# A change to a kernel

A Trainium2 kernel in Tile for eight cores. Each change is traced through the code before it is run; then its result is given, and at the end why.

## The inputs

From the reference program:

~~~python
kernel_name = 'mk_prb_d1_jaxref_r2_63489b'
~~~

The reference program's inputs, by name, type and shape, before any split over the cores:

~~~text
L0_attn_x: bfloat16 [8, 1024, 512]
L0_attn_W_in: bfloat16 [512, 2048]
L0_attn_conv_w: bfloat16 [1024, 1, 4]
L0_attn_conv_b: bfloat16 [1024]
L0_attn_W_x: bfloat16 [1024, 33]
L0_attn_A_log: bfloat16 [1024, 16]
L0_attn_D_param: bfloat16 [1024]
L0_attn_dt_bias: bfloat16 [1024]
L0_attn_W_out: bfloat16 [1024, 512]
L0_ffn_w_gate: bfloat16 [1408, 512]
L0_ffn_w_up: bfloat16 [1408, 512]
L0_ffn_w_down: bfloat16 [512, 1408]
~~~

## The kernel

This version passes the check below.

~~~python
import bisect
import numpy as np
import concourse.bass as bass
from concourse import mybir
from concourse.libnrt import (
    PhysicalAddress,
    get_dma_mask_from_physical,
    logical_to_physical_core_id,
)
dt = mybir.dt
BF, F32, I32, U16 = dt.bfloat16, dt.float32, dt.int32, dt.uint16
AF = mybir.ActivationFunctionType
ALU = mybir.AluOpType
AX = mybir.AxisListType
GROUPS = [list(range(8))]
CORES = ("core_a", "core_b", "hbm")
MAGIC = 1.5 * 2.0**22
TIE = 1.0 - 2.0**-21
def input_shard_spec():
    return {
        "L0_attn_x": (CORES, None, None),
        "L0_ffn_w_gate": (CORES, None),
        "L0_ffn_w_up": (CORES, None),
        "L0_ffn_w_down": (CORES, None),
    }
def kernel(tc, ins, outs):
    nc = tc.nc
    out = outs[0]
    T, DM, DI, NS, NI = 1024, 512, 1024, 16, 1408
    KD = DI // 128
    KM = DM // 128
    TT = T // 128
    CH = 512
    CHUNKS = [(0, 512), (512, 384), (896, 128)]
    SG = 4
    JB = 88
    x_d = ins["L0_attn_x"]
    cD = nc.dram_tensor("c_rows", [NS, T], BF)
    zD = nc.dram_tensor("z_rows", [128, KD, T], BF)
    xcD = nc.dram_tensor("xc_rows", [128, KD, T], BF)
    ident_d = nc.inline_tensor(np.eye(128, dtype=np.float32), name="ident_f32")
    v, act, pool_e, pe, sp = nc.vector, nc.scalar, nc.gpsimd, nc.tensor, nc.sync
    with (
        tc.sbuf_pool(name="const", bufs=1) as cp,
        tc.psum_pool(name="ps", bufs=1) as pp,
    ):
        def bank(tag, dtype=F32, shape=None):
            bufs = {"g": 3, "bu": 3, "y": 2}[tag]
            if shape is None:
                shape = [128, 512] if dtype == F32 else [128, 1024]
            return pp.tile(shape, dtype, tag=tag, bufs=bufs, name="ps_" + tag)
        rot = [0]
        def anybank(dtype=F32, shape=None):
            rot[0] += 1
            return bank(["bu", "y", "bu", "y", "bu"][rot[0] % 5], dtype, shape)
        ident = cp.tile([128, 128], BF, name="ident")
        pool_e.dma_start(out=ident[:], in_=ident_d[:])
        ident32 = cp.tile([128, 128], F32, name="ident32")
        alog = cp.tile([128, KD * NS], BF, name="alog")
        act.dma_start(out=alog[:], in_=ins["L0_attn_A_log"].rearrange("(p k) s -> p (k s)", k=KD))
        Aneg = cp.tile([128, KD * NS], F32, name="Aneg")
        cb_b = cp.tile([128, KD], BF, name="cb_b")
        cbias = cp.tile([128, KD], F32, name="cbias")
        dp_b = cp.tile([128, KD], BF, name="dp_b")
        db_b = cp.tile([128, KD], BF, name="db_b")
        dbias = cp.tile([128, KD], F32, name="dbias")
        cw_b = cp.tile([128, KD, 4], BF, name="cw_b")
        wx = cp.tile([128, KD, 33], BF, name="wx")
        diagD = cp.tile([128, KD, 128], BF, name="diagD")
        state = cp.tile([128, KD * NS], BF, name="state")
        xqT = cp.tile([128, KM, T], BF, name="xqT")
        dtt = cp.tile([128, KD, T], BF, name="dtt")
        uT = cp.tile([128, TT, DI], BF, name="uT")
        uTv = uT[:].rearrange("p t (k q) -> p t k q", k=KD)
        Bt = cp.tile([128, TT, NS], BF, name="Bt")
        identr = cp.tile([128, 128, SG], BF, name="identr")
        pool_e.tensor_copy(identr[:], ident[:].unsqueeze(2).to_broadcast([128, 128, SG]))
        mine = cp.tile([128, 2112], BF, name="mine", tag="mine")
        dBs = {}
        def diag_b(ci, g, t):
            if t == 0:
                dBs[ci, g] = cp.tile([128, CH // 128, 128, SG], BF, name="dB", bufs=NS // SG)
            b = Bt[:, CHUNKS[ci][0] // 128 + t, g * SG : g * SG + SG]
            v.tensor_tensor(dBs[ci, g][:, t], identr[:], b.unsqueeze(1).to_broadcast([128, 128, SG]), ALU.mult)
        def load_c(c0, n, g):
            b = cp.tile([128, SG, CH], BF, name="cB", bufs=NS // SG)
            sp.dma_start(out=b[:, :, 0:n], in_=cD[g * SG : g * SG + SG, c0 : c0 + n].partition_broadcast(128))
            return b
        front_pool = tc.sbuf_pool(name="front", bufs=1, side="right")
        fp = front_pool.__enter__()
        if True:
            early_pool = tc.sbuf_pool(name="early", bufs=1)
            ep = early_pool.__enter__()
            xin = ep.tile([128, TT, DM], BF, name="xin")
            def load_x(h):
                sp.dma_start(
                    out=xin[:, 2 * h : 2 * h + 2, :],
                    in_=x_d[0, 256 * h : 256 * h + 256, :].rearrange("(a p) f -> p a f", p=128),
                )
            load_x(0)
            load_x(1)
            win_d = ins["L0_attn_W_in"].rearrange("(k p) n -> p k n", p=128)
            winx = fp.tile([128, KM, DI], BF, name="win")
            winz = fp.tile([128, KM, DI], BF, name="winz")
            sp.dma_start(out=winx[:], in_=win_d[:, :, 0:DI])
            sp.dma_start(out=cw_b[:], in_=ins["L0_attn_conv_w"].rearrange("(p k) o c -> p k (o c)", k=KD))
            sp.dma_start(out=cb_b[:], in_=ins["L0_attn_conv_b"].rearrange("(p k) -> p k", k=KD))
            sp.dma_start(out=db_b[:], in_=ins["L0_attn_dt_bias"].rearrange("(p k) -> p k", k=KD))
            sp.dma_start(out=dp_b[:], in_=ins["L0_attn_D_param"].rearrange("(p k) -> p k", k=KD))
            sp.dma_start(out=wx[:], in_=ins["L0_attn_W_x"].rearrange("(p k) s -> p k s", k=KD))
            load_x(2)
            load_x(3)
            sp.dma_start(out=ident32[:], in_=ident_d[:])
            wgu = ep.tile([88, 4, DM], BF, name="wgu")
            sp.dma_start(out=wgu[:, 0:2, :], in_=ins["L0_ffn_w_gate"].rearrange("(e p) f -> p e f", p=88))
            sp.dma_start(out=wgu[:, 2:4, :], in_=ins["L0_ffn_w_up"].rearrange("(e p) f -> p e f", p=88))
            wd = ep.tile([64, NI], BF, name="wd")
            sp.dma_start(out=wd[:], in_=ins["L0_ffn_w_down"][:, :])
            sp.dma_start(out=winz[:], in_=win_d[:, :, DI:])
            plan = []
            later = []
            TS = 46.5
            def ev(t, fn, *args):
                if t >= TS:
                    later.append((int((t - TS) / 1.25), fn, args))
                else:
                    plan.append((t, len(plan), fn, args))
            E = lambda slot: TS + 1.25 * slot + 0.1
            def sl(slot, fn, *args):
                later.append((slot, fn, args))
            xnT = fp.tile([128, KM, T], BF, name="xnT")
            stats = fp.tile([128, TT, 6], F32, name="stats")
            mv = fp.tile([128, TT, 2], F32, name="mv")
            rstd = fp.tile([128, TT], F32, name="rstd")
            nmr = fp.tile([128, TT], F32, name="nmr")
            eps = fp.tile([128, 1], F32, name="eps")
            halo = fp.tile([128, KD, 4], BF, name="halo")
            xcs = {}
            wxv = winx[:].rearrange("p m (q k) -> p m k q", k=KD)
            S = {}
            def ln_stats(t):
                v.bn_stats(stats[:, t, :], xin[:, t, :])
                v.bn_aggr(mv[:, t, :], stats[:, t, :])
            def ln_sqrt(hs):
                act.activation(rstd[:, hs], mv[:, hs, 1], AF.Sqrt, bias=eps[:])
            def ln_rec(hs):
                v.reciprocal(rstd[:, hs], rstd[:, hs])
                v.scalar_tensor_tensor(nmr[:, hs], mv[:, hs, 0], -1.0, rstd[:, hs], ALU.mult, ALU.mult)
            def ln_norm(t):
                xnb = S["xnb", t] = ep.tile([128, DM], BF, name="xnb", bufs=2)
                v.tensor_scalar(xnb[:], xin[:, t, :], rstd[:, t : t + 1], nmr[:, t : t + 1], ALU.mult, ALU.add)
            def ln_tr(t):
                tp = S["lt", t] = bank("g", BF, [128, KM, 128])
                for k in range(KM):
                    pe.transpose(tp[:, k, :], S["xnb", t][:, 128 * k : 128 * k + 128], ident[:])
                del S["xnb", t]
            def ln_ev(t):
                act.copy(xnT[:, :, 128 * t : 128 * t + 128], S.pop(("lt", t))[:])
            ev(0, v.memset, eps[:], 1e-5)
            for h in range(4):
                b = 11 + 1.5 * h + (3 if h > 1 else 0)
                hs = slice(2 * h, 2 * h + 2)
                for i in range(2):
                    ev(b + 0.7 * i, ln_stats, 2 * h + i)
                ev(b + 1.6, ln_sqrt, hs)
                ev(b + 2.1, ln_rec, hs)
                for i in range(2):
                    ev(b + 2.3 + 0.2 * i, ln_norm, 2 * h + i)
                    ev(b + 2.6 + 0.4 * i, ln_tr, 2 * h + i)
                    ev(b + 3.2 + 0.4 * i, ln_ev, 2 * h + i)
            def small():
                v.tensor_copy(cbias[:], cb_b[:])
                v.tensor_copy(dbias[:], db_b[:])
            def conv_w(k):
                cwd = S["cwd", k] = ep.tile([128, 4, 128], BF, name="cwd", bufs=8)
                pool_e.tensor_tensor(
                    cwd[:],
                    ident[:].unsqueeze(1).to_broadcast([128, 4, 128]),
                    cw_b[:, k].unsqueeze(2).to_broadcast([128, 4, 128]),
                    ALU.mult,
                )
            def xb_mm(k, c):
                if k == 0:
                    xcs[c] = fp.tile([128, KD, 512], BF, name="xc", bufs=1)
                ps = S["xb", k, c] = anybank() if c == 0 else bank("g")
                for m in range(KM):
                    pe.matmul(ps[:], wxv[:, m, k, :], xnT[:, m, 512 * c : 512 * c + 512], start=(m == 0), stop=(m == KM - 1))
            def xb_ev(k, c):
                xbp = S["xbp", k, c] = ep.tile([128, 516], BF, name="xbp", bufs=2)
                if c:
                    pool_e.tensor_copy(xbp[:, 0:4], halo[:, k, :])
                else:
                    pool_e.memset(xbp[:, 0:4], 0.0)
                act.copy(xbp[:, 4:516], S.pop(("xb", k, c))[:])
                if c == 0:
                    pool_e.tensor_copy(halo[:, k, :], xbp[:, 512:516])
            def xb_conv(k, c):
                ps2 = S["cv", k, c] = anybank() if c == 0 else bank("g")
                xbp, cwd = S.pop(("xbp", k, c)), S["cwd", k]
                for j in range(4):
                    pe.matmul(ps2[:], cwd[:, j, :], xbp[:, 1 + j : 513 + j], start=(j == 0), stop=(j == 3))
                if c:
                    del S["cwd", k]
            def xb_silu(k, c):
                act.activation(xcs[c][:, k, :], S.pop(("cv", k, c))[:], AF.Identity if c else AF.Silu, bias=cbias[:, k : k + 1])
            def xb_silu1(h):
                act.activation(xcs[1][:, 4 * h : 4 * h + 4, :], xcs[1][:, 4 * h : 4 * h + 4, :], AF.Silu)
            ev(16.0, small)
            X0, XK = 18.5, 2.4
            for k in range(KD):
                b = X0 + XK * k
                ev(13 + k, conv_w, k)
                ev(b, xb_mm, k, 0)
                ev(b + 1.2, xb_ev, k, 0)
                ev(b + 4.5, xb_conv, k, 0)
                ev(b + 5.7, xb_silu, k, 0)
                sl(11 + 2 * k, xb_mm, k, 1)
                sl(12 + 2 * k, xb_ev, k, 1)
                sl(14 + 2 * k, xb_conv, k, 1)
                sl(15 + 2 * k, xb_silu, k, 1)
            for h in range(2):
                sl(30, xb_silu1, h)
            def q_tiles(key, nb, P, tg, nbuf):
                S[key] = (
                    ep.tile([128, 32], F32, name=tg + "q_s", bufs=2)[0:P, 0:nb],
                    ep.tile([128, 32], F32, name=tg + "q_r", bufs=2)[0:P, 0:nb],
                    ep.tile([128, 512], F32, name=tg + "q_v", bufs=nbuf)[0:P, 0 : nb * 16],
                    ep.tile([128, 512], F32, name=tg + "q_m", bufs=nbuf)[0:P, 0 : nb * 16],
                )
            t3 = lambda a: a.rearrange("p (b j) -> p b j", j=16)
            over = lambda a: a.unsqueeze(2).to_broadcast([a.shape[0], a.shape[1], 16])
            def q_scale(key, src, i):
                scale, rinv, va, ma = S[key]
                if i == 0:
                    v.tensor_reduce(scale, t3(src()), axis=AX.X, op=ALU.max, apply_absolute_value=True)
                elif i == 1:
                    v.tensor_scalar(scale, scale, 1.0 / 6.0, 1e-12, ALU.mult, ALU.max)
                elif i == 2:
                    v.reciprocal(rinv, scale)
                else:
                    v.tensor_scalar(rinv, rinv, TIE, None, ALU.mult)
            def q_div(key, src, eng):
                scale, rinv, va, ma = S[key]
                eng.tensor_tensor(t3(va), t3(src()), over(rinv), ALU.mult)
            def q_magic(key, i):
                scale, rinv, va, ma = S[key]
                if i == 0:
                    v.tensor_scalar(ma.bitcast(I32), va.bitcast(I32), 0x7F800000, None, ALU.bitwise_and)
                else:
                    v.tensor_scalar(ma, ma, 1.0, MAGIC, ALU.max, ALU.mult)
            def q_round(key, dst, eng, i):
                scale, rinv, va, ma = S[key]
                if i < 2:
                    eng.tensor_tensor(va, va, ma, (ALU.add, ALU.subtract)[i])
                else:
                    eng.tensor_tensor(dst(), t3(va), over(scale), ALU.mult)
                    del S[key]
            def quant_steps(key, src, dst, eng):
                steps = [(q_scale, key, src, i) for i in range(4)] + [(q_div, key, src, eng)]
                return steps + [(q_magic, key, i) for i in range(2)] + [(q_round, key, dst, eng, i) for i in range(3)]
            mgu = mine[:, 0:1408].rearrange("p (k m j b) -> p k m j b", k=KM, m=2, j=16)
            wdq = ep.tile([64, 16, JB], BF, name="wdq")
            def wq(i):
                src = wgu[:, i, :] if i < 4 else wd[:, 512 * (i - 4) : min(512 * (i - 3), NI)]
                P, nb = (88, 32) if i < 4 else (64, min(32, JB - 32 * (i - 4)))
                if i < 4:
                    S["wgq", i] = ep.tile([88, DM], BF, name="wgq", bufs=2)
                    dst = t3(S["wgq", i][:])
                else:
                    dst = wdq[:, :, 32 * (i - 4) : 32 * (i - 4) + nb].rearrange("p j b -> p b j")
                key = ("wq", i)
                b, st = WQ[i]
                ev(b, q_tiles, key, nb, P, "w", 1)
                for j, f in enumerate(quant_steps(key, lambda: src, lambda: dst, v)):
                    ev(b + st * j, *f)
            def wq_tr(m):
                tp = S["wt", m] = bank("g", BF, [128, KM, 2, 88])
                for k in range(KM):
                    for e in range(2):
                        pe.transpose(tp[:, k, e, :], S["wgq", 2 * m + e][:, 128 * k : 128 * k + 128], ident[0:88, 0:88])
            def wq_ev(m):
                tp = S.pop(("wt", m))
                for k in range(KM):
                    v.tensor_copy(
                        mgu[:, k, m].rearrange("p j b -> p b j"),
                        tp[:, k].rearrange("p e q -> p (e q)").rearrange("p (b j) -> p b j", j=16),
                    )
            def wd_tr():
                tp = S["wdt"] = bank("g", BF, [128, 11, 64])
                wdqf = wdq[:].rearrange("p j b -> p (j b)")
                for q in range(11):
                    pe.transpose(tp[:, q, :], wdqf[:, 128 * q : 128 * q + 128], ident[0:64, 0:64])
            def wd_ev():
                v.tensor_copy(mine[:, 1408:2112].rearrange("p (q n) -> p q n", n=64), S.pop("wdt")[:])
            WQ = [(20.5, 0.7), (27.7, 0.75), (35.4, 0.75)] + [(E(1 + 10 * i), 1.25) for i in range(4)]
            for i in range(7):
                wq(i)
            for m in range(2):
                ev(WQ[2 * m + 1][0] + 10 * WQ[2 * m + 1][1], wq_tr, m)
                ev(WQ[2 * m + 1][0] + 10 * WQ[2 * m + 1][1] + 2, wq_ev, m)
            sl(42, wd_tr)
            sl(44, wd_ev)
            def xq_in(t):
                xnf = S["xnf", t] = ep.tile([128, DM], F32, name="xnf", bufs=2)
                act.activation(xnf[:], xin[:, t, :], AF.Identity, scale=rstd[:, t : t + 1], bias=nmr[:, t : t + 1])
                q_tiles(("xq", t), 32, 128, "x", 1)
                S["xqd", t] = ep.tile([128, DM], BF, name="xq", bufs=2)
            def xq_tr(t):
                tp = S["xt", t] = bank("g", BF, [128, KM, 128])
                for k in range(KM):
                    pe.transpose(tp[:, k, :], S["xqd", t][:, 128 * k : 128 * k + 128], ident[:])
                del S["xqd", t]
            def xq_ev(t):
                act.copy(xqT[:, :, 128 * t : 128 * t + 128], S.pop(("xt", t))[:])
            def xq(t, b, lead, st, mg, late):
                ev(b - lead, xq_in, t)
                pos = [b + st * o for o in (1, 2, 3, 4, 4.2, mg, mg + 1, mg + 1.1, mg + 1.2, mg + 1.3)]
                steps = quant_steps(("xq", t), lambda: S["xnf", t][:], lambda: t3(S["xqd", t][:]), pool_e)
                for p, f in zip(pos, steps):
                    ev(p, *f)
                ev(b + late, xq_tr, t)
                ev(b + late + 2.5, xq_ev, t)
            for t in range(TT):
                if t < 3:
                    xq(t, 28.0 + 6.5 * t, 5.0, 0.75, 10.0, 14.0)
                else:
                    xq(t, E((0, 7, 14, 20, 26)[t - 3] + 1), 2.5, 1.25, 8.5, 18.5)
            def wx_dt(c, k):
                if k == 0:
                    S["dt", c] = bank("g")
                pe.matmul(S["dt", c][:], wx[:, k, 32:33].to_broadcast([128, 128]), xcs[c][:, k, :], start=(k == 0), stop=(k == KD - 1))
            def wx_b(c):
                psb = S["b", c] = bank("bu" if c == 0 else "g")
                for t in range(4):
                    for k in range(KD):
                        pe.matmul(psb[:, NS * t : NS * t + NS], xcs[c][:, k, 128 * t : 128 * t + 128], wx[:, k, 0:NS], start=(k == 0), stop=(k == KD - 1))
            def wx_bev(c):
                act.copy(Bt[:, 4 * c : 4 * c + 4, :], S.pop(("b", c))[:, 0 : 4 * NS].rearrange("p (t s) -> p t s", s=NS))
            def wx_c(c):
                psc = S["c", c] = bank("bu" if c == 0 else "g")
                for k in range(KD):
                    pe.matmul(psc[0:NS, :], wx[:, k, NS : 2 * NS], xcs[c][:, k, :], start=(k == 0), stop=(k == KD - 1))
            def wx_cev(c):
                crow = fp.tile([128, 512], BF, name="u", bufs=2)[0:NS, :]
                act.copy(crow, S.pop(("c", c))[0:NS, :])
                sp.dma_start(out=cD[:, 512 * c : 512 * c + 512], in_=crow)
            WX = X0 + XK * KD + 5.0
            for k in range(KD):
                ev(X0 + XK * k + (8.6 if k < KD - 1 else 6.5), wx_dt, 0, k)
            ev(WX + 0.3, wx_b, 0)
            ev(WX + 1.0, wx_bev, 0)
            ev(WX + 1.1, wx_c, 0)
            sl(0, wx_cev, 0)
            sl(50, wx_b, 1)
            sl(52, wx_bev, 1)
            sl(52, wx_c, 1)
            sl(54, wx_cev, 1)
            for k in range(KD):
                sl(56, wx_dt, 1, k)
            wz = lambda m, k: winz[:].rearrange("p m (q k) -> p m k q", k=KD)[:, m, k, :]
            def z_mm(k, c):
                ps = S["z", k] = bank("g")
                for m in range(KM):
                    pe.matmul(ps[:], wz(m, k), xnT[:, m, 512 * c : 512 * c + 512], start=(m == 0), stop=(m == KM - 1))
            def z_ev(k, c):
                if k == 0:
                    S["zs", c] = fp.tile([128, KD, 512], BF, name="zs", bufs=1)
                act.copy(S["zs", c][:, k, :], S.pop(("z", k))[:])
            def z_silu(h, c):
                hs = slice(4 * h, 4 * h + 4)
                act.activation(S["zs", c][:, hs, :], S["zs", c][:, hs, :], AF.Silu)
                sp.dma_start(out=zD[:, hs, 512 * c : 512 * c + 512], in_=S["zs", c][:, hs, :])
            for c, s0, st in ((0, 0, 8), (1, 35, 12)):
                for k in range(KD):
                    sl(s0 + st * k // 8, z_mm, k, c)
                    sl(s0 + st * k // 8 + 2, z_ev, k, c)
                for h in range(2):
                    sl(s0 + st + 2, z_silu, h, c)
            def sp_xc(c):
                sp.dma_start(out=xcD[:, :, 512 * c : 512 * c + 512], in_=xcs[c][:])
            def soft(c, k):
                act.activation(dtt[:, k, 512 * c : 512 * c + 512], S["dt", c][:], AF.Softplus, bias=dbias[:, k : k + 1])
            def u_mul(c, k):
                u = S["u", c, k] = fp.tile([128, 512], BF, name="u", bufs=2)
                v.tensor_tensor(u[:], dtt[:, k, 512 * c : 512 * c + 512], xcs[c][:, k, :], ALU.mult)
            def u_tr(c, k):
                u = S.pop(("u", c, k))
                tp = S["ut", c, k] = bank("g", BF, [128, 4, 128])
                for t in range(4):
                    pe.transpose(tp[:, t, :], u[:, 128 * t : 128 * t + 128], ident[:])
            def u_ev(c, k):
                v.tensor_copy(uTv[:, c * 4 : c * 4 + 4, k, :], S.pop(("ut", c, k))[:])
            SB = WX + 0.5
            for k in range(KD):
                plan.append((SB + 0.6 * k, len(plan), soft, (0, k)))
                if k == 0:
                    for o, f in ((0.9, u_mul), (1.6, u_tr), (2.4, u_ev)):
                        plan.append((SB + o, len(plan), f, (0, k)))
                else:
                    for o, f in ((0, u_mul), (0, u_tr), (1, u_ev)):
                        sl(k + o, f, 0, k)
                sl(59, soft, 1, k)
                for o, f in ((0, u_mul), (0, u_tr), (1, u_ev)):
                    sl(63 + k // 2 + o, f, 1, k)
            sl(0, sp_xc, 0)
            sl(67, sp_xc, 1)
            def a_exp():
                act.activation(Aneg[:], alog[:], AF.Exp)
            def a_neg():
                v.tensor_scalar(Aneg[:], Aneg[:], -1.0, None, ALU.mult)
            S["warm"] = fp.tile([128, 1], F32, name="warm")
            def silu_table():
                act.activation(S["warm"][:], eps[:], AF.Silu)
            ev(10, a_exp)
            ev(17, a_neg)
            ev(20.3, silu_table)
            def diag_d():
                pool_e.tensor_tensor(
                    diagD[:],
                    ident[:].unsqueeze(1).to_broadcast([128, KD, 128]),
                    dp_b[:].unsqueeze(2).to_broadcast([128, KD, 128]),
                    ALU.mult,
                )
            ev(23, diag_d)
            for g in range(NS // SG):
                for t in range(4):
                    plan.append((WX + 2.5 + g + 0.1 * t, len(plan), diag_b, (0, g, t)))
            ET = mybir.EngineType
            with tc.manual_schedule(engines={ET.PE, ET.Activation, ET.DVE, ET.Pool}):
                for _, _, fn, args in sorted(plan, key=lambda e: e[:2]):
                    fn(*args)
            pools = [None, None]
            NG = NS // SG
            slots = [(ci, k, g, si) for ci in range(len(CHUNKS)) for k in range(KD) for g in range(NG) for si in range(SG)]
            PER = KD * NS
            SLOT_US = {512: 1.5, 384: 0.9, 256: 0.6, 128: 0.34}
            stime = [0.0]
            for ci, _, _, _ in slots:
                stime.append(stime[-1] + SLOT_US[CHUNKS[ci][1]])
            events = {}
            def at(slot, fn):
                events.setdefault(max(slot, 0), []).append(fn)
            def at_us(t, fn):
                at(min(bisect.bisect_left(stime, t), len(slots) + 40), fn)
            cBs, dAs, bus, hhs, yps, xts, zts, ygs, obs = {}, {}, {}, {}, {}, {}, {}, {}, {}
            ffn_t = {}
            def ctx(ci):
                c0, n = CHUNKS[ci]
                return c0, n, slice(c0, c0 + n), n // 128, c0 // 128
            LAST = len(CHUNKS) - 1
            wst = cp.tile([128, KD * NS], BF, name="wst")
            dt0 = cp.tile([128, KD], F32, name="dt0")
            def carry(k):
                ks = slice(k * NS, k * NS + NS)
                if k == 0:
                    act.copy(dt0[:], dtt[:, :, CHUNKS[LAST][0]])
                act.activation(wst[:, ks], Aneg[:, ks], AF.Exp, scale=dt0[:, k : k + 1])
                pool_e.tensor_tensor(wst[:, ks], wst[:, ks], state[:, ks], ALU.mult)
            dA4 = []
            def do_exp(j):
                ci, k, g, si = slots[j]
                c0, n, cs, nt, T0 = ctx(ci)
                col = k * NS + g * SG + si
                if ci == LAST:
                    G = (j - LAST * PER) // SG
                    if si == 0 and G < 5:
                        dA4.append(cp.tile([128, CH], BF, name="dA", bufs=LEXP + 1))
                        v.memset(dA4[G][:].rearrange("p (s t) -> p s t", s=SG)[:, :, 0], 0.0)
                    act.activation(
                        dA4[G % 5][:, 128 * si + 1 : 128 * si + 128], dtt[:, k, c0 + 1 : c0 + n], AF.Exp,
                        scale=Aneg[:, col : col + 1],
                    )
                    return
                x = int(ci > 0)
                dA = cp.tile([128, CH], BF, name="dA", bufs=LEXP + 1)
                act.activation(dA[:, 0 : n + x], dtt[:, k, c0 - x : c0 + n], AF.Exp, scale=Aneg[:, col : col + 1])
                dAs[j] = dA
            def lbu(j):
                return LBU + 2 if slots[j][0] == LAST else LBU
            def do_bu(j):
                ci, k, g, si = slots[j]
                c0, n, cs, nt, T0 = ctx(ci)
                if ci == LAST and si:
                    return
                bu = bank("bu")
                bus[j] = bu
                col = k * NS + g * SG + si
                if ci == LAST:
                    bu4 = bu[:].rearrange("p (s t) -> p s t", s=SG)
                    dB = dBs[ci, g][:, 0].rearrange("p q s -> p s q")
                    pe.matmul(bu4[:, :, 0], uTv[:, T0, k, :], dB[:, :, 0], start=True, stop=False)
                    pe.matmul(bu4[:, :, 0], ident[:], wst[:, col : col + SG], start=False, stop=True)
                    pe.matmul(bu4[:, :, 1:], uTv[:, T0, k, :], dB[:, :, 1:], start=True, stop=True)
                    return
                x = int(ci > 0)
                if x:
                    pe.matmul(bu[:, 0:1], ident[:], state[:, col : col + 1], start=True, stop=True)
                for t in range(nt):
                    pe.matmul(bu[:, x + 128 * t : x + 128 * t + 128], uTv[:, T0 + t, k, :], dBs[ci, g][:, t, :, si], start=True, stop=True)
            def do_scan(j):
                ci, k, g, si = slots[j]
                c0, n, cs, nt, T0 = ctx(ci)
                x = int(0 < ci < LAST)
                G = j // SG
                if si == 0 and ci < LAST:
                    hhs[G] = cp.tile([128, SG, CH], BF, name="hh", bufs=4)
                elif si == 0 and G % 2 == 0:
                    hhs[G] = hhs[G + 1] = mp.tile([128, 2, CH], BF, name="hhL", tag="hv", bufs=2)
                if ci < LAST:
                    v.tensor_tensor_scan(
                        hhs[j // SG][:, si, 0 : n + x], dAs.pop(j)[:, 0 : n + x], bus.pop(j)[:, 0 : n + x],
                        0.0, ALU.mult, ALU.add,
                    )
                elif si == SG - 1:
                    dA = dA4[(j - LAST * PER) // SG % 5]
                    v.tensor_tensor_scan(hhs[G][:, G % 2, :], dA[:], bus.pop(j - si)[:], 0.0, ALU.mult, ALU.add)
            def states(G):
                ci = slots[G * SG][0]
                n = CHUNKS[ci][1]
                x = int(0 < ci < LAST)
                if ci == LAST:
                    return hhs[G][:, G % 2, :].rearrange("p (s t) -> p s t", s=SG)
                return hhs[G][:, :, x : n + x]
            def do_hc(G):
                ci, k, g, _ = slots[G * SG]
                c0, n, cs, nt, T0 = ctx(ci)
                hh = states(G)
                if ci + 1 < len(CHUNKS):
                    pool_e.tensor_copy(state[:, k * NS + g * SG : k * NS + g * SG + SG], hh[:, :, n - 1])
                final = ci == LAST and (G % 6 == 0 or G >= len(slots) // SG - 2)
                (v if final else pool_e).tensor_tensor(hh, hh, cBs[ci, g][:, :, 0:n], ALU.mult)
            def do_yacc(G, si):
                ci, k, g, _ = slots[G * SG]
                c0, n, cs, nt, T0 = ctx(ci)
                if g == 0 and si == 0:
                    yps[ci, k] = bank("y")
                    pe.matmul(yps[ci, k][:, 0:n], diagD[:, k, :], xts.pop((ci, k))[:, 0:n], start=True, stop=False)
                pe.matmul(yps[ci, k][:, 0:n], ident[:], states(G)[:, si, :], start=False, stop=(g == NG - 1 and si == SG - 1))
                if si == SG - 1:
                    hhs.pop(G)
            def do_yg(ci, k):
                c0, n, cs, nt, T0 = ctx(ci)
                if k == 0:
                    pool, tag = ((cp, "ygA"), (pools[1], "ygB"))[ci % 2]
                    ygs[ci] = pool.tile([128, KD, n], BF, name=f"yg{ci}", tag=tag, bufs=1)
                yg, yp, zt = ygs[ci][:, k, 0:n], yps.pop((ci, k))[:, 0:n], zts.pop((ci, k))[:, 0:n]
                if ci == LAST or (ci == 1 and k == KD - 1):
                    v.tensor_tensor(yg, yp, zt, ALU.mult)
                else:
                    act.copy(yg, yp)
                    at(16 * KD * ci + 16 * k + 32, lambda: v.tensor_tensor(yg, yg, zt, ALU.mult))
            def do_loads(ci, k):
                c0, n, cs, nt, T0 = ctx(ci)
                xts[ci, k] = cp.tile([128, CH], BF, name="xtl", bufs=2)
                sp.dma_start(out=xts[ci, k][:, 0:n], in_=xcD[:, k, cs])
            def do_load_z(ci, k):
                c0, n, cs, nt, T0 = ctx(ci)
                zts[ci, k] = cp.tile([128, CH], BF, name="ztl", bufs=2)
                sp.dma_start(out=zts[ci, k][:, 0:n], in_=zD[:, k, cs])
            def do_loads_all(ci):
                c0, n, cs, nt, T0 = ctx(ci)
                xa = mp.tile([128, KD, n], BF, name="xa", tag="hg", bufs=2)
                sp.dma_start(out=xa[:], in_=xcD[:, :, cs])
                za = mp.tile([128, KD, n], BF, name="za", tag="hu", bufs=2)
                sp.dma_start(out=za[:], in_=zD[:, :, cs])
                for k in range(KD):
                    xts[ci, k], zts[ci, k] = xa[:, k, :], za[:, k, :]
            def load_c_last():
                c0, n, cs, nt, T0 = ctx(LAST)
                for h, tag in enumerate(("hb", "hm")):
                    b = mp.tile([128, 2, SG, n], BF, name="cL", tag=tag, bufs=1)
                    sp.dma_start(
                        out=b[:].rearrange("p g s t -> p (g s) t"),
                        in_=cD[2 * SG * h : 2 * SG * h + 2 * SG, cs].partition_broadcast(128),
                    )
                    for g in range(2):
                        cBs[LAST, 2 * h + g] = b[:, g]
            def ffn_mm(t, u):
                jg, m = u // 2, u % 2
                if u == 0:
                    ffn_t[t] = {
                        "h0": mp.tile([128, NI], BF, name="hg", bufs=2),
                        "h1": mp.tile([128, NI], BF, name="hu", bufs=2),
                    }
                ps = bank("g")
                for k in range(KM):
                    pe.matmul(ps[:, 0:352], xqT[:, k, 128 * t : 128 * t + 128], ev_gu[:, k, m, 4 * jg : 4 * jg + 4], start=(k == 0), stop=(k == KM - 1))
                ffn_t[t]["ps", u] = ps
            def ffn_ev(t, u):
                jg, m = u // 2, u % 2
                act.copy(ffn_t[t][f"h{m}"][:, 352 * jg : 352 * jg + 352], ffn_t[t].pop(("ps", u))[:, 0:352])
            def ffn_silu(t):
                act.activation(ffn_t[t]["h0"][:], ffn_t[t]["h0"][:], AF.Silu)
            def ffn_q(t, i):
                d = ffn_t[t]
                if i == 0:
                    hb = d["hb"] = mp.tile([128, NI], BF, name="hb", bufs=1)
                    v.tensor_tensor(hb[:], d["h0"][:], d["h1"][:], ALU.mult)
                elif i == 1:
                    v.tensor_scalar(d["h1"][:].bitcast(U16), d["hb"][:].bitcast(U16), 0x7FFF, None, ALU.bitwise_and)
                elif i < 6:
                    w = NI >> (i - 1)
                    v.tensor_tensor(d["h1"][:, 0:w], d["h1"][:, 0:w], d["h1"][:, w : 2 * w], ALU.max)
                elif i == 6:
                    sc = d["sc"] = mp.tile([128, JB], BF, name="sc", bufs=2)
                    v.tensor_scalar(sc[:], d["h1"][:, 0:JB], 1.0 / 6.0, 1e-12, ALU.mult, ALU.max)
                elif i == 7:
                    rc = d["rc"] = mp.tile([128, JB], BF, name="rc", bufs=1)
                    with nc.allow_low_precision(reason="the bf16 reciprocal multiplies bf16 values"):
                        v.reciprocal(rc[:], d["sc"][:])
                elif i == 8:
                    hv = d["hv"] = mp.tile([128, NI], BF, name="hv", bufs=2)
                    v.tensor_tensor(j3(hv[:]), j3(d["hb"][:]), d["rc"][:].unsqueeze(1).to_broadcast([128, 16, JB]), ALU.mult)
                elif i == 9:
                    hm = d["hm"] = mp.tile([128, NI], BF, name="hm", bufs=1)
                    v.tensor_scalar(hm[:].bitcast(U16), d["hv"][:].bitcast(U16), 0x7F80, None, ALU.bitwise_and)
                else:
                    v.tensor_scalar(d["hm"][:], d["hm"][:], 1.0, 96.0, ALU.max, ALU.mult)
            j3 = lambda a: a.rearrange("p (j b) -> p j b", b=JB)
            def ffn_q7(t, op):
                d = ffn_t[t]
                pool_e.tensor_tensor(d["hv"][:], d["hv"][:], d["hm"][:], op)
            def ffn_q8(t):
                d = ffn_t[t]
                v.tensor_tensor(j3(d["hv"][:]), j3(d["hv"][:]), d["sc"][:].unsqueeze(1).to_broadcast([128, 16, JB]), ALU.mult)
            def ffn_tr(t, h):
                d = ffn_t[t]
                if h == 0:
                    d["hT"] = mp.tile([128, 11, 128], BF, name="hT", bufs=1)
                    d["xr"] = mp.tile([128, DM], BF, name="xr", bufs=1)
                    sp.dma_start(out=d["xr"][:], in_=x_d[0, 128 * t : 128 * t + 128, :])
                q0, q1 = ((0, 6), (6, 11))[h]
                tp = d["tp", h] = bank("g", BF, [128, 6, 128])
                for q in range(q0, q1):
                    pe.transpose(tp[:, q - q0, :], d["hv"][:, 128 * q : 128 * q + 128], ident[:])
            def ffn_trc(t, h):
                d = ffn_t[t]
                q0, q1 = ((0, 6), (6, 11))[h]
                act.copy(d["hT"][:, q0:q1, :], d.pop(("tp", h))[:, 0 : q1 - q0, :])
            def ffn_dn(t, i):
                d = ffn_t[t]
                if i == 0:
                    d["po"] = bank("g")
                for q in range(4 * i, min(4 * i + 4, 11)):
                    pe.matmul(d["po"][:], d["hT"][:, q, :], ev_d[:, q], start=(q == 0), stop=False)
                if i == 2:
                    pe.matmul(d["po"][:], ident[:], d["xr"][:], start=False, stop=True)
            def ffn_out(t):
                act.copy(ffnx[:, t, :], ffn_t.pop(t)["po"][:])
            def wo_start(ci, t, q):
                if q == 0:
                    obs[ci, t] = bank("g")
                qs = slice(128 * q, 128 * q + 128)
                pe.matmul(obs[ci, t][:, qs], ident32[:], ffnx[:, ctx(ci)[4] + t, qs], start=(q == 0), stop=False)
            def wo_mm(ci, t, k):
                pe.matmul(obs[ci, t][:], ygs[ci][:, k, 128 * t : 128 * t + 128], wout[:, k, :], start=False, stop=(k == KD - 1))
            def wo_add(ci, t):
                if t == 0:
                    obs[ci] = cp.tile([128, CH // 128, DM], BF, name="ob", tag="mine")
                act.copy(obs[ci][:, t, :], obs.pop((ci, t))[:])
            def deliver(ci):
                c0, n, cs, nt, T0 = ctx(ci)
                ob = obs[ci]
                gath = ap.tile([128, 8, CH // 128, DM], BF, name="gath", tag="big")
                with tc.collective(replica_groups=GROUPS, shared_outs=[gath[:]], sems=1, stream=f"out{ci}") as cc:
                    for arm in tc.SwitchCoreId([mybir.EngineType.Pool], n=128):
                        r = arm.logical % 8
                        root = logical_to_physical_core_id(arm.logical - r, arm.node_id_4)
                        rpa = PhysicalAddress.from_phys(root, node_id=arm.node_id_4)
                        if r:
                            cc.remote_dma(
                                gath[:, r, 0:nt], ob[:, 0:nt], remote_sem=cc.sems[0], pid=rpa.pnc, routing_id=rpa.rid,
                                dma_engine_mask=get_dma_mask_from_physical(int(arm) % 128, root),
                            )
                        else:
                            cc.wait_entry_barrier(synchronizes=[gath[:]])
                            m = 0
                            for q in range(1, 8):
                                qp = logical_to_physical_core_id(arm.logical + q, arm.node_id_4)
                                m += bin(get_dma_mask_from_physical(qp, root)).count("1")
                            cc.wait_inc(cc.sems[0], m, acquire=[gath[:]])
                pid = nc.sync.partition_id()
                o_v = out[:, cs, :].rearrange("r (t p) f -> r p t f", p=128)
                sp.dma_start(out=o_v[0], in_=ob[:, 0:nt])
                if ci == LAST:
                    sp.dma_start(out=o_v[1:8, :, 0].rearrange("r p f -> p r f"), in_=gath[:, 1:8, 0], cond=(pid < 1))
                else:
                    for r in range(1, 8):
                        sp.dma_start(out=o_v[r], in_=gath[:, r, 0:nt], cond=(pid < 1))
            PH1, PH2 = 47, 69
            NSL = len(slots)
            LEXP, LBU = 6, 2
            for j, (ci, k, g, si) in enumerate(slots):
                G = j // SG
                if si == 0 and g == 0:
                    if ci < 2:
                        at(j - 18, lambda ci=ci, k=k: do_loads(ci, k))
                        at(max(j - 3, 13), lambda ci=ci, k=k: do_load_z(ci, k))
                    elif k == 0:
                        at(PER + 60, lambda ci=ci: do_loads_all(ci))
                if k == 0 and si == 0:
                    if ci:
                        for t in range(CHUNKS[ci][1] // 128):
                            at(j - 16 + SG - LBU + 1 + 3 * t, lambda ci=ci, g=g, t=t: diag_b(ci, g, t))
                    if ci == LAST:
                        if g == 0:
                            at(j - 28, load_c_last)
                    else:
                        at(j - 16 + 8 if ci else 0, lambda ci=ci, g=g: cBs.__setitem__((ci, g), load_c(CHUNKS[ci][0], CHUNKS[ci][1], g)))
                if si == SG - 1:
                    at(j + 1, lambda G=G: do_hc(G))
                    for i in range(SG):
                        at(j + SG + 4 + i, lambda G=G, i=i: do_yacc(G, i))
                    if g == NG - 1:
                        at(j + 2 * SG + 5, lambda ci=ci, k=k: do_yg(ci, k))
            t0, PT, WO1 = 103.5, 16.5, 108
            for k in range(KD):
                at(LAST * PER + 16 * k - 14, lambda k=k: carry(k))
            for t in range(TT):
                b = t0 + PT * t
                for u in range(8):
                    at_us(b + 4 + 1.5 * u, lambda t=t, u=u: ffn_mm(t, u))
                    at_us(b + 5.6 + 1.5 * u, lambda t=t, u=u: ffn_ev(t, u))
                at_us(b + 16.5, lambda t=t: ffn_silu(t))
                for i in range(11):
                    at_us(b + 21 + 1.2 * i, lambda t=t, i=i: ffn_q(t, i))
                at_us(b + 34, lambda t=t: ffn_q7(t, ALU.add))
                at_us(b + 40, lambda t=t: ffn_q7(t, ALU.subtract))
                at_us(b + 47, lambda t=t: ffn_q8(t))
                for h in range(2):
                    at_us(b + 54 + 1.5 * h, lambda t=t, h=h: ffn_tr(t, h))
                    at_us(b + 56 + 1.5 * h, lambda t=t, h=h: ffn_trc(t, h))
                for i in range(3):
                    at_us(b + 59.5 + 1.5 * i, lambda t=t, i=i: ffn_dn(t, i))
                at_us(b + 65, lambda t=t: ffn_out(t))
            for ci, (c0, n) in enumerate(CHUNKS):
                nt = n // 128
                if ci == 0:
                    for t in range(nt):
                        j0 = bisect.bisect_left(stime, t0 + PT * 7 + (0.5, 17, 25, 33)[t])
                        for q in range(4):
                            at(j0 + q // 2, lambda ci=ci, t=t, q=q: wo_start(ci, t, q))
                        for k in range(KD):
                            at(j0 + 2 + k // 2, lambda ci=ci, t=t, k=k: wo_mm(ci, t, k))
                        at(j0 + 7, lambda ci=ci, t=t: wo_add(ci, t))
                    at_us(t0 + PT * 7 + 73, lambda ci=ci: deliver(ci))
                else:
                    js = ci * PER + (WO1 if ci == 1 else 24)
                    for t in range(nt):
                        for q in range(4):
                            at(js + 4 * t + q, lambda ci=ci, t=t, q=q: wo_start(ci, t, q))
                    js += 4 * nt
                    for k in range(KD):
                        for t in range(nt):
                            jj = max(js + nt * k + t, ci * PER + 16 * k + 15 + 2 * SG + 11 + t)
                            at(jj, lambda ci=ci, t=t, k=k: wo_mm(ci, t, k))
                    for t in range(nt):
                        at(jj + (4 if ci == 1 else 0) + t, lambda ci=ci, t=t: wo_add(ci, t))
                    at(jj + 6 + nt, lambda ci=ci: deliver(ci))
            early_events = {}
            for slot, fn, args in later:
                early_events.setdefault(slot, []).append(lambda fn=fn, args=args: fn(*args))
            for slot, fns in early_events.items():
                events[slot] = fns + events.get(slot, [])
            def run(j0, j1):
                with tc.manual_schedule(engines={ET.PE, ET.Activation, ET.DVE, ET.Pool}):
                    if j0 == 0:
                        for j in range(LEXP):
                            do_exp(j)
                        for j in range(LBU):
                            do_bu(j)
                    for j in range(j0, j1):
                        if j + LEXP < NSL:
                            do_exp(j + LEXP)
                        for i in range(j, min(j + 8, NSL)):
                            if i - lbu(i) == j:
                                do_bu(i)
                        if j < NSL:
                            do_scan(j)
                        for fn in events.pop(j, ()):
                            fn()
            run(0, PH1)
            early_pool.__exit__(None, None, None)
            main_pool = tc.sbuf_pool(name="main", bufs=1, reuse_waits="tile")
            ap = pools[1] = main_pool.__enter__()
            every = ap.tile([128, 8, 2112], BF, name="every", tag="big")
            with tc.collective(replica_groups=GROUPS, shared_outs=[every[:]], sems=1) as cc:
                cc.remote_dma_broadcast_einops(every[:], mine[:], remote_sem=cc.sems[0], repeat="R p f -> S p R f")
                cc.wait_inc(cc.sems[0], 16, acquire=[every[:]])
            ev_gu = every[:, :, 0:1408].rearrange("p r (k m j b) -> p k m j r b", k=KM, m=2, j=16)
            ev_d = every[:, :, 1408:2112].rearrange("p r (q n) -> p q r n", n=64)
            run(PH1, PH2)
            front_pool.__exit__(None, None, None)
            mid_pool = tc.sbuf_pool(name="mid", bufs=1, side="right", reuse_waits="tile")
            mp = mid_pool.__enter__()
            pools[0] = mp
            ffnx = mp.tile([128, TT, DM], F32, name="ffnx")
            wout = mp.tile([128, KD, DM], BF, name="wout")
            sp.dma_start(out=wout[:], in_=ins["L0_attn_W_out"].rearrange("(p k) n -> p k n", k=KD))
            run(PH2, max(NSL, max(events) + 1))
            mid_pool.__exit__(None, None, None)
            main_pool.__exit__(None, None, None)
~~~

## The check

Each version is built for the chip and then run in the instruction-level simulator with its race detector on. The run must end, and the outputs must be finite and agree with the reference within bounds. A version can fail by a data race, a semaphore race, a deadlock, NaN or inf, wrong values, a read of memory that it has not written, or a refusal by the build. The simulator fills memory that was never written with NaN and refuses most reads of bytes that still belong to an earlier tile. Tile gives a tile its slot at its first write; tiles of one tag take their slots in the order in which the code first writes them, while other ready work may be reordered; a deadlock over slots is found when the kernel is built.

## Change 1, to the kernel above

~~~diff
--- before.py
+++ after.py
@@ -457,17 +457,26 @@
                 act.activation(wst[:, ks], Aneg[:, ks], AF.Exp, scale=dt0[:, k : k + 1])
                 pool_e.tensor_tensor(wst[:, ks], wst[:, ks], state[:, ks], ALU.mult)
             dA4 = []
+            NDA = 11
+            def eslot(j):
+                if j < LAST * PER:
+                    return j - LEXP
+                return max(j - 4 * NDA + 4, 0 if j < LAST * PER + 24 else 244 + (j - LAST * PER - 24) // 2)
             def do_exp(j):
                 ci, k, g, si = slots[j]
                 c0, n, cs, nt, T0 = ctx(ci)
                 col = k * NS + g * SG + si
                 if ci == LAST:
                     G = (j - LAST * PER) // SG
-                    if si == 0 and G < 5:
-                        dA4.append(cp.tile([128, CH], BF, name="dA", bufs=LEXP + 1))
-                        v.memset(dA4[G][:].rearrange("p (s t) -> p s t", s=SG)[:, :, 0], 0.0)
+                    if si == 0 and G in (0, 2, 4):
+                        two = mp.tile([128, 2, CH], BF, name="dA2", tag=("hg", "hu", "hT")[G // 2], bufs=(2, 2, 1)[G // 2])
+                        dA4.extend((two[:, 0], two[:, 1]))
+                    elif si == 0 and 6 <= G < NDA:
+                        dA4.append(cp.tile([128, CH], BF, name="dA", bufs=LEXP + 1)[:])
+                    if si == 0 and G < NDA:
+                        v.memset(dA4[G].rearrange("p (s t) -> p s t", s=SG)[:, :, 0], 0.0)
                     act.activation(
-                        dA4[G % 5][:, 128 * si + 1 : 128 * si + 128], dtt[:, k, c0 + 1 : c0 + n], AF.Exp,
+                        dA4[G % NDA][:, 128 * si + 1 : 128 * si + 128], dtt[:, k, c0 + 1 : c0 + n], AF.Exp,
                         scale=Aneg[:, col : col + 1],
                     )
                     return
@@ -512,8 +521,8 @@
                         0.0, ALU.mult, ALU.add,
                     )
                 elif si == SG - 1:
-                    dA = dA4[(j - LAST * PER) // SG % 5]
-                    v.tensor_tensor_scan(hhs[G][:, G % 2, :], dA[:], bus.pop(j - si)[:], 0.0, ALU.mult, ALU.add)
+                    dA = dA4[(j - LAST * PER) // SG % NDA]
+                    v.tensor_tensor_scan(hhs[G][:, G % 2, :], dA, bus.pop(j - si)[:], 0.0, ALU.mult, ALU.add)
             def states(G):
                 ci = slots[G * SG][0]
                 n = CHUNKS[ci][1]
@@ -712,7 +721,7 @@
                     for i in range(SG):
                         at(j + SG + 4 + i, lambda G=G, i=i: do_yacc(G, i))
                     if g == NG - 1:
-                        at(j + 2 * SG + 5, lambda ci=ci, k=k: do_yg(ci, k))
+                        at(j + 2 * SG + 5 + (8 if ci == 1 and k == KD - 1 else 0), lambda ci=ci, k=k: do_yg(ci, k))
             t0, PT, WO1 = 103.5, 16.5, 108
             for k in range(KD):
                 at(LAST * PER + 16 * k - 14, lambda k=k: carry(k))
@@ -752,7 +761,7 @@
                     js += 4 * nt
                     for k in range(KD):
                         for t in range(nt):
-                            jj = max(js + nt * k + t, ci * PER + 16 * k + 15 + 2 * SG + 11 + t)
+                            jj = max(js + nt * k + t, ci * PER + 16 * k + 15 + 2 * SG + (19 if ci == 1 and k == KD - 1 else 11) + t)
                             at(jj, lambda ci=ci, t=t, k=k: wo_mm(ci, t, k))
                     for t in range(nt):
                         at(jj + (4 if ci == 1 else 0) + t, lambda ci=ci, t=t: wo_add(ci, t))
@@ -770,8 +779,9 @@
                         for j in range(LBU):
                             do_bu(j)
                     for j in range(j0, j1):
-                        if j + LEXP < NSL:
-                            do_exp(j + LEXP)
+                        for i in range(j, min(j + 4 * NDA, NSL)):
+                            if eslot(i) == j:
+                                do_exp(i)
                         for i in range(j, min(j + 8, NSL)):
                             if i - lbu(i) == j:
                                 do_bu(i)
~~~

### Trace

1. The diff, hunk by hunk.
   - Hunk 1 adds `NDA = 11` and `eslot`. `do_exp` takes scan buffers for the last chunk from `mp` tags `hg`, `hu`, `hT` (two groups per tile) and from `cp` tag `dA` for groups 6 to 10.
   - Hunk 2 indexes `dA4` modulo `NDA` in the scan.
   - Hunk 3 delays `do_yg(1, 7)` by 8 slots (PSUM `y`, tile `ygB`).
   - Hunk 4 raises the earliest slot of `wo_mm(1, t, 7)` by 8 (PSUM `g`).
   - Hunk 5 makes `run` call `do_exp(i)` where `eslot(i) == j`.

2. Slots. `PER` = 8·16 = 128, so chunk 1 is slots 128 to 255, the last chunk is 256 to 383, and `LAST * PER` = 256.
   - For j < 256, `eslot` is j−6, as before.
   - For 256, `max(216, 0)` = 216; for 279 it is 239.
   - 280 and 281 give 244, 284 gives 246, 287 gives 247, 288 gives 248, 300 gives 260, 383 gives 343.
   - The search covers i up to j+43, and the largest lead is 40, so each exponential is issued exactly once. Slots 0 to 5 still come from the prologue.

3. Does a reused `dA4` entry lose data before its scan? Group G is scanned at 256+4G+3. Group G+11 starts at 256+4(G+11)−40 = 256+4G+4. For G=0 that is scan 259 and rewrite 260, and the gap is the same for all later groups. The rewrite follows the scan in code, and Tile orders this write after that read. Column 0 of each segment is zeroed once and the exponentials write only columns 1 to 127. `dtt[:, k, 897:1024]` comes from `soft(1, k)` at slot 59, before slot 216. This closes.

4. Do the borrowed `mp` tiles fit and come free? Each needs 2·512·2 = 2048 bytes, while `hg`, `hu` and `hT` tiles are 1408·2 = 2816 bytes.
   - By `stime`, slot 128 is 192 µs and each chunk 1 slot is 0.9 µs.
   - Token tile 7 has b = 219. The code makes its `hg` and `hu` tiles at 223 µs, slot 163. `xa` and `za` take tile 6's buffers at slot 188.
   - Tile 7's `h0` is last read at 240 µs, slot 182, and `h1` at 247.2 µs, slot 190. The new tiles come at 216 and 224.
   - Tile 7's `hT` is last read by `ffn_dn(7, 2)` at 281.5 µs, slot 228. The new tile comes at 232.
   All three holders end earlier in code, so this closes. The memsets write bf16 SBUF views on VectorE, which are ordinary operands.

5. Is there a free `dA` buffer for group 6? The tag has `bufs=LEXP + 1` = 7. At step 244 the loop first reaches i=250: `do_exp(250)` allocates a `dA`. Scans up to 243 have been written, so tiles 244 to 250 are live, which is seven. Then i=280 has si=0 and G=6, and it runs `cp.tile([128, CH], BF, name="dA", bufs=LEXP + 1)`, whose first write is `v.memset(dA4[G]...)`.
   - That eighth tile needs tile 244 released.
   - Tile 244 is released by its reader, `v.tensor_tensor_scan` in `do_scan(244)`, which the loop calls after the exponentials of the same step.
   - Both are VectorE instructions in `tc.manual_schedule(engines={ET.PE, ET.Activation, ET.DVE, ET.Pool})`, so they stand in code order. The Trainium skill states that VectorE's queue is strict FIFO, so the scan cannot pass a waiting memset.
   The memset waits for the scan, and the scan stands behind the memset: a cycle.

6. Does the kernel before the change rule out this count? There, `do_exp(256)` came at step 250 with tiles 250 to 255 live, six, and the new tile made seven. The next came at 254 with fewer chunk 1 tiles. So seven buffers sufficed. The new spacing puts group 6 beside a full set of seven. Group 7 at step 246 repeats the pattern: group 6's tile stays held, so 252 and then group 7 ask for space while 246 and later await scans behind the second memset.

7. Does the delayed `do_yg(1, 7)` starve the two `y` banks? It moves from 268 to 255+8+5+8 = 276. `yps[2, 0]` starts at 267 in the other bank, freed by `do_yg(1, 6)` at 252. `yps[2, 1]` starts at 283, after 276. `zts[1, 7]` and `ygB` stay held until then with no competing writer. This closes.

8. Does the later `wo_mm` hold the `g` banks too long? For ci=1, nt=3, `js` after the starts is 236+12 = 248. For k=7 the slot is max(269+t, 128+112+15+8+19+t) = 282+t: 282, 283, 284. `wo_add(1, t)` runs at 288, 289, 290.
   - `wo_start(1, t, 0)` took a `g` bank at 236, 240 and 244, and `g` has 3 banks. Each `obs` tile lives until its `wo_add`.
   - `wo_start(2, 0, 0)` is at js = 256+24 = 280, with `obs[ci, t] = bank("g")` and a TensorE matmul as first write.
   That matmul needs a bank freed by `wo_add(1, 0)`, which needs `wo_mm(1, 0, 7)` at 282, later in the same TensorE order. Matmuls start and complete in program order by the Trainium skill. Before the change those were at 274 to 276, ahead of 280, with the add on ScalarE at 280, so the wait could be met. Here is a second cycle, independent of the first.

9. Does `wo_mm(1, t, 7)` read `ygB` after its write? `do_yg` at 276 precedes 282, so that read is ordered.

10. Weighing. Two slot cycles follow from counts that no timing alters: the `dA` tag on VectorE at step 244, and the `g` banks on TensorE at step 280. The first is met earlier. Buffer reuse, the borrowed tags and the `y` banks are sound. The forecast is a deadlock over slots, to be found while the kernel is built.

Verdict before the run: it deadlocks (chance of passing: 4 in 100).

### Result

The version deadlocked.

~~~text
concourse.bass_interp.DeadlockException: Deadlock detected!
Tile ps_bu_4899 (needed by I-4900, InstMatmult from kernel.py::506) is waiting for a slot of tag 'bu' of pool 'ps' (bufs=3); all of that tag's slots are held by ps_bu_4854, ps_bu_4867, ps_bu_4883.
Tile dA_4879 (needed by I-4880, InstMemset from kernel.py::477) is waiting for a slot of tag 'dA' (without tag= or offset=, a tile's tag is its name) of pool 'const' (bufs=7); all of that tag's slots are held by dA_4646, dA_4657, dA_4668, dA_4842, dA_4852, dA_4865, dA_4877.
If the tiles on a line above must be live at the same time, raise bufs= for their tag or give some of them another tag.
Core 0, ins I-4882, InstActivation from kernel.py::478 deadlocked waiting for instruction I-4881, InstActivation from kernel.py::478 to start in instruction I-4882
Core 0, ins I-4889, InstTensorScalarPtr from kernel.py::519 deadlocked waiting for instruction I-4880, InstMemset from kernel.py::477 to start in instruction I-4889
Core 0, ins I-4896, InstActivation from kernel.py::485 deadlocked waiting for instruction I-4880, InstMemset from kernel.py::477 to start in instruction I-4896
Core 0, ins I-4896, InstActivation from kernel.py::485 deadlocked waiting for instruction I-4882, InstActivation from kernel.py::478 to start in instruction I-4896
Core 0, ins I-4897, InstActivation from kernel.py::478 deadlocked waiting for instruction I-4896, InstActivation from kernel.py::485 to start in instruction I-4897
Core 0, ins I-4898, InstActivation from kernel.py::478 deadlocked waiting for instruction I-4897, InstActivation from kernel.py::478 to start in instruction I-4898
Core 0, ins I-4901, InstMatmult from kernel.py::508 deadlocked waiting for instruction I-4900, InstMatmult from kernel.py::506 to start in instruction I-4901
Core 0, ins I-4902, InstMatmult from kernel.py::508 deadlocked waiting for instruction I-4900, InstMatmult from kernel.py::506 to start in instruction I-4902
[cut]
~~~

## Trying a fix

Step 5 found it: dA_4879, first written by memset I-4880, is group 6's tile beside seven holders of bufs=7. Its bound 244 in `eslot` must become 250. Step 8's cycle over `g` is not in the printed lines, but stands; its `wo_start` must follow `wo_add(1, 0)`.

~~~diff
--- before.py
+++ after.py
@@ -462,5 +462,5 @@
                 if j < LAST * PER:
                     return j - LEXP
-                return max(j - 4 * NDA + 4, 0 if j < LAST * PER + 24 else 244 + (j - LAST * PER - 24) // 2)
+                return max(j - 4 * NDA + 4, 0 if j < LAST * PER + 24 else 250 + (j - LAST * PER - 24) // 2)
             def do_exp(j):
                 ci, k, g, si = slots[j]
@@ -755,5 +755,5 @@
                     at_us(t0 + PT * 7 + 73, lambda ci=ci: deliver(ci))
                 else:
-                    js = ci * PER + (WO1 if ci == 1 else 24)
+                    js = ci * PER + (WO1 if ci == 1 else 32)
                     for t in range(nt):
                         for q in range(4):
~~~

At step 250 tiles 250 to 255 are six and group 6 makes seven; group 7 at 252 makes six. Group 11 still starts at 260, after scan 259. `wo_start(2, 0, 0)` moves to 288, coded after `wo_add(1, 0)` of that step, and its first `wo_mm` comes at 292. The risk is a third fault behind these two, such as a borrowed `mp` tile or the later delivery; the counts printed for the borrowed tiles close. Chance of passing: 87 in 100.

The patched version passed the check.

The run confirms that both patched lines together pass the check. It tests neither alone, and the patched version was not run on a chip. The patch cures the fault for the check. It gives up some lead: group 6 starts at step 250 instead of 244, and `wo_start(2, 0, 0)` at 288 instead of 280. A larger `bufs` for `dA` is another place for the first cycle, if SBUF has room.

## Why change 1 failed

The first rule is code order on one engine under the manual schedule combined with the `bufs` count, both in the code: a first write must not wait for a tile whose last reader stands behind it. Before the change, step 250 needed six live tiles plus one, and each release stood earlier in code.

The second rule is the same for the `g` banks on TensorE. Before the change the last `wo_mm(1, t, 7)` calls stood ahead of `wo_start(2, 0, 0)`.

On a chip. The build stops while the instructions are being ordered, so no program exists and nothing reaches a chip.

The trace in hindsight. The forecast was right. Step 5 decided it and holds. Step 8's second cycle recounts: `wo_start(2, 0, 0)` at 280, `wo_mm(1, t, 7)` at 282 to 284, `wo_add` at 288 to 290, with all three `g` banks held. The message does not show it, and no run tested it alone. The patched version lacks it: 24 becomes 32, so the start moves to 256+32 = 288, where `wo_add(1, 0)` stands earlier in code.

To carry over. When a change issues first writes earlier under a manual schedule, or moves the last readers of a full tag later, count the tag's live tiles at that step, and check whether the instruction that frees a slot stands later on the same engine as the write that waits for it, or depends on one that does.
